# A change to a kernel

A Trainium2 kernel in raw Bass. Each change is traced through the code before it is run; then its result is given, and at the end why.

## The inputs

From the reference program:

~~~python
kernel_name = 'mk_macaron_d1_jaxref_r4_b3d023'
~~~

The reference program's inputs, by name, type and shape:

~~~text
L0_attn_x: float32 [2, 4096, 256]
L0_attn_Wk: float32 [256, 256]
L0_attn_bk: float32 [256]
L0_attn_Wv: float32 [256, 256]
L0_attn_bv: float32 [256]
L0_attn_ln_g: float32 [256]
L0_attn_ln_b: float32 [256]
L0_attn_Wo: float32 [256, 256]
L0_attn_bo: float32 [256]
L0_ffn_W_r: float32 [256, 256]
L0_ffn_W_k: float32 [256, 256]
L0_ffn_W_v: float32 [256, 256]
L0_ffn_mu_r: float32 [256]
L0_ffn_mu_k: float32 [256]
~~~

## The kernel

This version passes the check below. Parts that the changes do not touch are left out, as marked.

~~~python
from contextlib import ExitStack
import concourse.bass as bass
from concourse import mybir
F32 = mybir.dt.float32
F32R = mybir.dt.float32r
BF16 = mybir.dt.bfloat16
I32 = mybir.dt.int32
ALU = mybir.AluOpType
ACT = mybir.ActivationFunctionType
P = 128
LN_EPS = 1e-5
NORM_EPS = 1e-12
STAT = 6
def need(engine, semaphore, count):
    if isinstance(count, int) and count <= 0:
        return
    engine.wait_ge(semaphore, count)
def rounds(engine, n, before, peel, body):
    def has(done, left):
        return lambda b, d: b + d >= -2 * done and b + d < 2 * (left + 1)
# ... lines 21 to 33 left out
    return bass.AP(tensor=first.tensor, offset=first.offset,
                   ap=[list(first.ap[0]), [(c - a) * n, 2], [(b - a) * n, 2], [1, n]])
def at(j, b, d):
    return j + (b + d) // 2, (b + d) % 2
def macaron(nc, x, w_kv, w_o, w_r, w_k, w_v, columns, out):
    B, L, D = x.shape
    FC = D // P
    NT = L // P
    Q = D // 4
    CT = 4
    CW = CT * P
    NJ = NT // CT
    NP = NT // 2
    NS = B * NJ
    MS = B * NP
    assert B == 2 and D == 2 * P and L % CW == 0
    with ExitStack() as ctx:
        def sb(name, shape, dt=F32):
            return ctx.enter_context(nc.sbuf_tensor(name, shape, dt))
        def sem(name):
            return ctx.enter_context(nc.semaphore(name))
        res = sb("res", [P, B * NT * D])
        wkv = sb("wkv", [P, FC, 2 * D])
        wo = sb("wo", [P, FC, D])
        wffn = sb("wffn", [P, 3, FC, D])
        wffn_hi = sb("wffn_hi", [P, 2, FC, D], F32R)
        wffn_lo = sb("wffn_lo", [P, 2, FC, D], F32R)
        cols = sb("cols", [P, 7 * FC])
        lng, lnb = (cols[:, i * FC:(i + 1) * FC] for i in (2, 3))
        cols_less_one = sb("cols_less_one", [P, 2 * FC])
        mur_less_one, muk_less_one = (cols_less_one[:, i * FC:(i + 1) * FC] for i in range(2))
        bias = cols[:, 4 * FC:]
        bias_rest = sb("bias_rest", [P, 3 * FC])
        bias_part = sb("bias_part", [P, 2, 3 * FC], BF16)
        bias_lines = sb("bias_lines", [P, 3 * FC, P])
        bias3 = sb("bias3", [P, 3 * D], BF16)
        ones = sb("ones", [P, P], BF16)
# ... lines 71 to 76 stand in the diff
        minus_half = sb("minus_half", [P, CT])
        minus_one = sb("minus_one", [P, CT])
        eps_tile = sb("eps_tile", [P, CT])
        least = sb("least", [P, 1])
        minus_least = sb("minus_least", [P, 1])
# ... lines 82 to 88 left out
        xn = sb("xn", [P, 2, CT, D])
# ... lines 90 to 99 left out
        gating_buffers = sb("gating_buffers", [P, 2, CT * D])
        gate, gated = (gating_buffers[:, i, :].rearrange("p (t n) -> p t n", n=D) for i in range(2))
        x_st = sb("x_st", [P, CT, STAT])
        x_mv = sb("x_mv", [P, CT, 2])
        x_moments = sb("x_moments", [P, B, NT, 2])
        x_var = sb("x_var", [P, B, NT])
        x_std = sb("x_std", [P, B, NT])
        x_rstd = sb("x_rstd", [P, B, NT])
        x_shift = sb("x_shift", [P, B, NT])
# ... lines 109 to 121 stand in the diff
        kinv = sb("kinv", [P, 2, Q])
        khat = sb("khat", [P, 2, 2, D])
        bprod = xn[:, :, :, :].rearrange("p i t (c n) -> p i (t c) n", n=Q)
        rprod = gating_buffers[:, :, :].rearrange("p i (c n) -> p i c n", n=Q)
        bhalf = sb("bhalf", [P, 2, 2, D])
        rhalf = sb("rhalf", [P, 2, 2, D])
        bound = kact[:, :, :].rearrange("p b (t n) -> p b t n", n=D)
        ret = sb("ret", [P, 2, 2, D])
        normed = sb("normed", [P, 2, D])
        normedT = sb("normedT", [P, FC, 2 * P])
        bank = [ctx.enter_context(nc.psum_tensor(f"bank{i}", [P, 2, 512], F32)) for i in range(4)]
        k_ps, v_ps = bank[1][:, :, :], bank[3][:, :, :]
        transpose_banks, receptance_banks = ([bank[i][:, :, :], bank[2 - i][:, :, :]] for i in (0, 2))
        v_flat = v_ps.rearrange("p h n -> p (h n)")
        v_tok = v_ps.rearrange("p h (t n) -> p (h t) n", n=D)
        t_bank = bank[0][:, 0, :].rearrange("p (f t) -> p f t", f=FC)
        o_bank = bank[0][:, 1, :].rearrange("p (t n) -> p t n", t=2)
        keys = bank[1][:, 0, :].rearrange("p (t n) -> p t n", t=2)
        rt_bank = bank[1][:, 1, :].rearrange("p (f t) -> p f t", f=FC)
        values = [bank[2][:, b, :].rearrange("p (t n) -> p t n", t=2) for b in range(2)]
        memory = [bank[3][:, b, 0:D] for b in range(2)]
        def tiles(tile, n):
            return res[:, bass.ds(tile * D, n * D)].rearrange("p (t n) -> p t n", n=D)
        def rows(dram, b, j, n):
            return dram[b, bass.ds(j * (n * P), n * P), :].rearrange("(t p) n -> p t n", p=P)
        consts_in = sem("consts_in")
        wo_in = sem("wo_in")
        wkv_in = sem("wkv_in")
        consts_pool = sem("consts_pool")
        setup = sem("setup")
        lnb_folded = sem("lnb_folded")
        bias_lines_ready = sem("bias_lines_ready")
# ... lines 154 to 159 stand in the diff
        x_in = [sem(f"x_in{b}") for b in range(2)]
        x_out = [sem(f"x_out{b}") for b in range(2)]
        FFN_SEMS = ["st_done", "stats_done", "var_done", "rstd_done", "shift_done", "xn_done", "T_done", "carry_done", "xnT_done",
# ... lines 163 to 169 stand in the diff
        def for_tiles(name):
            return [sem(f"m_{name}{i}_done") for i in range(2)]
        bprod_done, bhalf_done, bound_done = for_tiles("bprod"), for_tiles("bhalf"), for_tiles("bound")
        rprod_done, rhalf_done, ret_done = for_tiles("rprod"), for_tiles("rhalf"), for_tiles("ret")
        upto_done, after_done = for_tiles("upto"), for_tiles("after")
        def x_ready(engine, stage, b, j):
            if stage == 0:
# ... lines 177 to 185 left out
        def bind_halves(engine, j, b, i):
            s = 2 * j + b
            engine.wait_ge(bprod_done[i], s + 1)
            need(engine, bound_done[i], s)
            p = bprod[:, i, :, :]
            engine.tensor_tensor(quarters(bhalf[:, i, 0, :]), picked(p, BIND_PLUS), picked(p, BIND_MINUS), ALU.subtract)
            engine.tensor_tensor(quarters(bhalf[:, i, 1, :]), picked(p, BIND_REST[0]), picked(p, BIND_REST[1]),
                                 ALU.add).then_inc(bhalf_done[i], 1)
        def bind_total(engine, j, b, i):
# ... lines 195 to 197 left out
            engine.tensor_tensor(bound[:, b, i, :], bhalf[:, i, 0, :], bhalf[:, i, 1, :], ALU.add).then_inc(bound_done[i], 1)
# ... lines 199 to 201 left out
        def ret_halves(engine, j, b, i):
# ... lines 203 to 207 left out
            engine.tensor_tensor(quarters(rhalf[:, i, 1, :]), picked(p, RET_REST[0]), picked(p, RET_REST[1]),
                                 ALU.add).then_inc(rhalf_done[i], 1)
        def ret_total(engine, j, b, i):
# ... lines 211 to 213 left out
            engine.tensor_tensor(ret[:, b, i, :], rhalf[:, i, 0, :], rhalf[:, i, 1, :], ALU.add).then_inc(ret_done[i], 1)
        def key_low(engine, ops, e, j, b):
            s = 2 * j + b
            engine.wait_ge(e["xkhi_done"], s + 1)
            ops.tensor_tensor(xk_lo[:, :, :], xk[:, :, :], xk_hi[:, :, :].bitcast(F32),
                              ALU.subtract).then_inc(e["xklo_done"], 1)
        @block.sync
        def _(sp):
# ... lines 222 to 228 left out
            sp.dma_start(wo[:, :, :], w_o.rearrange("(f p) n -> p f n", p=P)).then_inc(wo_in, 16)
            w_kv_rows = w_kv.rearrange("(f p) n -> p f n", p=P)
            sp.dma_start(wkv[:, :, 0:2 * Q], w_kv_rows[:, :, 0:2 * Q]).then_inc(wkv_in, 16)
            sp.dma_start(wkv[:, :, 2 * Q:3 * Q], w_kv_rows[:, :, 3 * Q:4 * Q]).then_inc(wkv_in, 16)
            sp.dma_start(wkv[:, :, 3 * Q:4 * Q], w_kv_rows[:, :, 2 * Q:3 * Q]).then_inc(wkv_in, 16)
            sp.dma_start(wkv[:, :, D:], w_kv_rows[:, :, D:]).then_inc(wkv_in, 16)
# ... lines 235 to 250 left out
            sp.wait_ge(x_out[0], 16 * NJ)
            sp.wait_ge(x_out[1], 16 * (NJ + 1))
        @block.vector
        def _(dve):
# ... lines 255 to 260 left out
            def split_weights_high():
                dve.wait_ge(consts_in, 16 * 4)
                nc.vector.tensor_scalar(cols_less_one[:, :], cols[:, 0:2 * FC], -1.0, None, ALU.add)
                nc.vector.tensor_scalar(wffn[:, 2, :, :], wffn[:, 2, :, :], 0.5, None, ALU.mult)
                own(nc.vector.tensor_copy(wffn_hi[:, :, :, :], wffn[:, 0:2, :, :]))
            def split_weights_low(first, end):
                nc.vector.tensor_tensor(wffn_lo[:, first:end, :, :], wffn[:, first:end, :, :],
                                        wffn_hi[:, first:end, :, :].bitcast(F32), ALU.subtract).then_inc(weights_ready, 1)
            def prepare_memory():
                dve.wait_ge(lnb_folded, 1)
                own(nc.vector.tensor_tensor(bias[:, 2 * FC:], v_ps[:, 0, 0:FC], bias[:, 2 * FC:], ALU.add))
                own(nc.vector.tensor_copy(bias_part[:, 0, :], bias))
                nc.vector.tensor_copy(bias_lines[:, :, 0], bias_part[:, 0, :])
                own(nc.vector.tensor_tensor(bias_rest[:, :], bias, bias_part[:, 0, :], ALU.subtract))
                own(nc.vector.tensor_copy(bias_part[:, 1, :], bias_rest[:, :]))
                nc.vector.tensor_copy(bias_lines[:, :, 32], bias_part[:, 1, :])
# ... lines 277 to 284 stand in the diff
                r_tok = receptance_banks[stage].rearrange("p h (t n) -> p (h t) n", n=D)
                def stats(j, b):
                    x_ready(dve, stage, b, j)
                    t = tiles(b * NT + j * CT, CT)
                    for i in range(CT):
                        last = nc.vector.bn_stats(st[:, b, i, :], t[:, i, :])
                    last.then_inc(e["st_done"], 1)
                def aggregate(j, b):
                    for i in range(CT):
                        last = nc.vector.bn_aggr(mv[:, b, i, :], st[:, b, i, :])
                    last.then_inc(e["stats_done"], 1)
                def difference(j, b):
                    s = 2 * j + b
                    dve.wait_ge(e["xnT_done"], s + 1)
                    need(dve, e["xr_done"], FC * s)
                    nc.vector.tensor_tensor(diff[:, :, :], xT_ps, xnT[:, b, :, 0:CW], ALU.subtract).then_inc(e["diff_done"], 1)
                def mix(j, b, f, dst, mu_less_one, read, done):
                    s = 2 * j + b
                    dve.wait_ge(e["diff_done"], s + 1)
                    for semaphore, each in read:
                        need(dve, e[semaphore], each * s)
                    nc.vector.scalar_tensor_tensor(dst[:, f, :], diff[:, f, :], mu_less_one[:, f:f + 1], xT_ps[:, f, :],
                                                   ALU.mult, ALU.add).then_inc(e[done], 1)
                def square(j, b, o):
                    s = 2 * j + b
                    dve.wait_ge(e["relu_done"], 2 * s + o + 1)
                    need(dve, e["v_done"], 2 * s)
                    nc.vector.tensor_tensor(kact[:, o, :], relu_k[:, o, :], k_ps[:, o, :], ALU.mult).then_inc(e["kact_done"], 1)
                def gating(j, b):
# ... lines 314 to 316 left out
                    need(dve, e["res_done"], s)
                    nc.vector.tensor_tensor(gated, v_tok, gate, ALU.mult).then_inc(e["gated_done"], 1)
# ... lines 319 to 322 left out
                def own_wait(s):
                    need(dve, e["shift_done"], s - 1)
                    dve.wait_ge(e["st_done"], s + 1)
# ... lines 326 to 330 left out
                def memory_stats(j, b):
                    s = 2 * j + b
                    dve.wait_ge(e["res_done"], s + 1)
                    t = tiles(b * NT + j * CT, CT)
                    for i in range(CT):
# ... lines 336 to 347 stand in the diff
                    mix_key(0, 0, 1)
                    meanwhile()
                    mix_receptance(0, 0, 0)
                    mix_receptance(0, 0, 1)
                    key_low(dve, nc.vector, e, 0, 0)
                def body(j, has):
                    for b in range(2):
                        nj, nb = at(j, b, 1)
                        mixing = has(b, 1)
                        first = not has(b, -1)
                        if has(b, -1):
                            gating(*at(j, b, -1))
# ... lines 360 to 372 left out
                        if stage == 0 and has(b, -1):
                            memory_stats(*at(j, b, -1))
                def steps():
# ... lines 376 to 378 left out
                def last_blocks():
                    dve.wait_ge(e["gate_done"], NS)
                    dve.wait_ge(e["res_done"], NS - 1)
                    for h in range(2):
                        span = slice(h * CT // 2, (h + 1) * CT // 2)
                        dve.wait_ge(e["v_done"], 2 * (NS - 1) + h + 1)
                        nc.vector.tensor_tensor(gated[:, span, :], v_tok[:, span, :], gate[:, span, :],
                                                ALU.mult).then_inc(e["gated_done"], 1)
                        dve.wait_ge(e["gated_done"], NS + h)
                        t = tiles(2 * NT - CT + h * CT // 2, CT // 2)
                        nc.vector.tensor_tensor(t, t, gated[:, span, :], ALU.add).then_inc(last_done, 1)
                return stats_of, memory_stats, first_mix, steps, last_gating, last_blocks
            def mem():
                def x_variance(n, first, end):
                    dve.wait_ge(m["x_moments_done"], 2 * (end // CT))
                    nc.vector.tensor_scalar(x_var[:, :, first:end], x_moments[:, :, first:end, 1], LN_EPS, None,
                                            ALU.add).then_inc(m["x_var_done"], 1)
                def x_scales(n, first, end):
                    dve.wait_ge(m["x_std_done"], n + 1)
                    nc.vector.reciprocal(x_rstd[:, :, first:end], x_std[:, :, first:end]).then_inc(m["x_rstd_done"], 1)
                    dve.wait_ge(m["x_rstd_done"], n + 1)
                    nc.vector.tensor_scalar(x_gain[:, :, first:end], x_rstd[:, :, first:end], 1.0, None, ALU.add)
                    nc.vector.scalar_tensor_tensor(x_shift[:, :, first:end], x_moments[:, :, first:end, 0], -1.0,
                                                   x_rstd[:, :, first:end], ALU.mult, ALU.mult).then_inc(m["x_scales_done"], 1)
                def ln_stats(j, b):
                    s = 2 * j + b
                    need(dve, m["normed_done"], s - 1)
                    for i in range(2):
                        dve.wait_ge(ret_done[i], s + 1)
                        nc.vector.bn_stats(n_st[:, b, i, :], ret[:, b, i, :]).then_inc(m["st_done"], 1)
                def ln_moments(j, b):
                    s = 2 * j + b
# ... lines 411 to 427 stand in the diff
                def key_sum(j, b):
# ... lines 429 to 436 stand in the diff
                    need(dve, m["khat_done"], s)
                    nc.vector.reciprocal(kinv[:, :, :], knorm[:, :, :]).then_inc(m["kinv_done"], 1)
                def key_unit(j, b):
                    s = 2 * j + b
                    dve.wait_ge(m["kinv_done"], s + 1)
                    dve.wait_ge(m["ksq_done"], s + 1)
                    need(dve, rprod_done[1], s - 1)
                    nc.vector.tensor_tensor(khat[:, b, :, :].rearrange("p t (c n) -> p t c n", n=Q),
                                            keys.rearrange("p t (c n) -> p t c n", n=Q),
                                            kinv[:, :, :].unsqueeze(2).to_broadcast([P, 2, 4, Q]), ALU.mult).then_inc(m["khat_done"], 1)
                def all_products(dst, b, i, of, done):
                    nc.vector.tensor_tensor(
                        dst[:, i, :, :].rearrange("p (a b) n -> p a b n", a=4),
                        of.rearrange("p (a n) -> p a n", n=Q).unsqueeze(2).to_broadcast([P, 4, 4, Q]),
                        khat[:, b, i, :].rearrange("p (b n) -> p b n", n=Q).unsqueeze(1).to_broadcast([P, 4, 4, Q]),
                        ALU.mult).then_inc(done, 1)
                def bind(j, b, i):
# ... lines 454 to 456 left out
                    need(dve, bound_done[i], s)
                    all_products(bprod, b, i, values[b][:, i, :], bprod_done[i])
                def retrieve(j, b, i):
                    s = 2 * j + b
                    need(dve, ret_done[i], s)
# ... lines 462 to 472 left out
                def store_x(j, b):
# ... lines 474 to 477 left out
                    nc.vector.tensor_tensor(t, o_bank, t, ALU.add).then_inc(m["x_done"], 1)
                def body(j, has, start_last):
                    for b in range(2):
                        behind = has(b, -1)
                        if not has(b, 1):
                            start_last()
                        if has(b, 1):
                            key_unit(*at(j, b, 1))
                            bind(*at(j, b, 1), 0)
                        retrieve(j, b, 0)
                        if behind:
                            ln_stats(*at(j, b, -1))
                        if has(b, 1):
                            bind(*at(j, b, 1), 1)
                        if behind:
                            own_stats(*at(j, b, -1))
# ... lines 494 to 508 stand in the diff
                    rounds(dve, NP, 2, 2, lambda j, has: body(j, has, start_last))
                def last_layernorm():
                    store_x(NP - 2, 1)
# ... lines 512 to 520 stand in the diff
                return x_variance, x_scales, first_bind, steps, last_layernorm, last_store
            stats_of, memory_stats, first_mix, ffn_steps, last_gating, _ = ffn(0)
            x_variance, x_scales, first_bind, mem_steps, last_layernorm, last_store = mem()
            nc.vector.memset(ones[:, :], 1.0)
            stats_of(0, 0)
            split_weights_high()
            split_weights_low(0, 1)
# ... lines 528 to 533 stand in the diff
            last_gating()
            x_scales(0, 0, NT - CT)
            memory_stats(NJ - 1, 1)
            x_variance(1, NT - CT, NT)
            first_bind()
            x_scales(1, NT - CT, NT)
            stats_of, _, first_mix, ffn_steps, _, last_blocks = ffn(1)
# ... lines 541 to 547 left out
            ffn_steps()
            last_blocks()
        @block.scalar
        def _(act):
            tables = 0
            def load_table(function):
                nonlocal tables
                need(act, table_loaded, tables)
                nc.scalar.activation(spare_act[:, :], eps_tile[:, 0:1], function).then_inc(table_loaded, 1)
                tables += 1
            def ffn(stage):
                e = ffn_sems[stage]
                xT_ps = transpose_banks[stage]
                r_tok = receptance_banks[stage].rearrange("p h (t n) -> p (h t) n", n=D)
                def evict_xT(j, b, first):
                    s = 2 * j + b
                    act.wait_ge(e["T_done"], s + 1)
                    need(act, e["diff_done"], s - 1)
                    if not first:
                        nc.scalar.copy(xnT[:, b, :, 0:1], xnT[:, b, :, CW:CW + 1]).then_inc(e["carry_done"], 1)
                        act.wait_ge(e["carry_done"], s - 1)
                    nc.scalar.copy(xnT[:, b, :, 1:CW + 1], xT_ps).then_inc(e["xnT_done"], 1)
                def normalize(j, b):
                    s = 2 * j + b
                    act.wait_ge(e["shift_done"], s + 1)
                    need(act, e["T_done"], s - 1)
                    t = tiles(b * NT + j * CT, CT)
                    for i in range(CT):
                        last = nc.scalar.activation(xn[:, b, i, :], t[:, i, :], ACT.Identity, bias=shift[:, b, i:i + 1],
                                                    scale=rstd[:, b, i:i + 1])
                    last.then_inc(e["xn_done"], 1)
                def key_high(j, b):
                    s = 2 * j + b
                    act.wait_ge(e["xk_done"], FC * (s + 1))
                    need(act, e["k_done"], 2 * s)
                    nc.scalar.copy(xk_hi[:, :, :], xk[:, :, :]).then_inc(e["xkhi_done"], 1)
                def receptance_high(j, b):
                    s = 2 * j + b
                    act.wait_ge(e["xr_done"], FC * (s + 1))
                    need(act, e["r_done"], s)
                    nc.scalar.copy(xr_hi[:, :, :], xr[:, :, :]).then_inc(e["xrhi_done"], 1)
                def relu(j, b, o):
                    s = 2 * j + b
# ... lines 591 to 596 stand in the diff
                    need(act, e["gated_done"], s)
                    nc.scalar.activation(gate, r_tok, ACT.Sigmoid).then_inc(e["gate_done"], 1)
                def first_block(before_key, after_key):
                    evict_xT(0, 0, True)
                    normalize(0, 1)
# ... lines 602 to 606 left out
                    if stage == 1:
                        load_table(ACT.Sigmoid)
                def body(j, has):
                    for b in range(2):
# ... lines 611 to 616 stand in the diff
                            normalize(1, 0)
                        if has(b, 1):
                            key_high(*at(j, b, 1))
                            receptance_high(*at(j, b, 1))
                        sigmoid(j, b)
                        if has(b, 2):
# ... lines 623 to 636 stand in the diff
                    t = tiles(b * NT + j * 2, 2)
                    for i in range(2):
                        last = nc.scalar.activation(m_xn[:, i, :], t[:, i, :], ACT.Identity, bias=x_shift[:, b, bass.ds(j * 2 + i, 1)],
                                                    scale=x_rstd[:, b, bass.ds(j * 2 + i, 1)])
                    last.then_inc(m["xn_done"], 1)
                def add_normalized(j, b):
                    t = tiles(b * NT + j * 2, 2)
                    for i in range(2):
                        last = nc.scalar.activation(t[:, i, :], t[:, i, :], ACT.Identity, bias=x_shift[:, b, bass.ds(j * 2 + i, 1)],
                                                    scale=x_gain[:, b, bass.ds(j * 2 + i, 1)])
                    last.then_inc(m["res_done"], 1)
                def evict_xT(j, b):
                    s = 2 * j + b
                    act.wait_ge(m["T_done"], s + 1)
                    need(act, m["V_done"], s)
                    nc.scalar.copy(m_xnT[:, :, :], t_bank).then_inc(m["xnT_done"], 1)
                def key_square(j, b):
# ... lines 654 to 660 stand in the diff
                    nc.scalar.activation(above[:, :, :], ksum[:, :, :], ACT.Relu, bias=minus_least[:, :]).then_inc(m["above_done"], 1)
                    act.wait_ge(m["above_done"], s + 1)
                    need(act, m["kinv_done"], s)
# ... lines 664 to 674 stand in the diff
                    act.wait_ge(m["nT_done"], s + 1)
# ... lines 676 to 681 stand in the diff
                    normalize(0, 0)
                    evict_xT(0, 0)
                    add_normalized(0, 0)
                    normalize(0, 1)
                    key_square(0, 0)
                    evict_xT(0, 1)
                    key_norm(0, 0)
                    add_normalized(0, 1)
# ... lines 690 to 695 stand in the diff
                    for b in range(2):
                        ahead, behind = has(b, 2), has(b, -2)
                        if behind:
                            ret_normalize(j - 1, b)
                        if ahead:
                            evict_xT(j + 1, b)
                        if behind:
# ... lines 703 to 706 left out
                        if has(b, -1):
                            std(*at(j, b, -1))
                        if ahead:
                            key_norm(j + 1, b)
                        if has(b, 3):
                            normalize(*at(j, b, 3))
                def steps():
                    rounds(act, NP, 2, 2, body)
                def last_but_one():
                    evict_nT(NP - 1, 0)
                def last_layernorm():
                    std(NP - 1, 1)
                    ret_normalize(NP - 1, 1)
                    evict_nT(NP - 1, 1)
# ... lines 721 to 727 stand in the diff
            act.wait_ge(bias_rows_ready, 1)
            nc.scalar.copy(bias3[:, 0:2 * Q], v_flat[:, 0:2 * Q])
            nc.scalar.copy(bias3[:, 2 * Q:3 * Q], v_flat[:, 3 * Q:4 * Q])
            nc.scalar.copy(bias3[:, 3 * Q:4 * Q], v_flat[:, 2 * Q:3 * Q])
            nc.scalar.copy(bias3[:, D:], v_flat[:, D:3 * D]).then_inc(bias_rows_ready, 1)
# ... lines 733 to 739 stand in the diff
            first_block(last_but_one, last_layernorm)
            ffn_steps()
        @block.gpsimd
        def _(pool):
            def prepare():
# ... lines 745 to 750 stand in the diff
                nc.gpsimd.memset(minus_half[:, :], -0.5)
                nc.gpsimd.memset(minus_one[:, :], -1.0)
                nc.gpsimd.memset(eps_tile[:, :], LN_EPS)
                nc.gpsimd.memset(least[:, :], NORM_EPS ** 2)
                nc.gpsimd.memset(minus_least[:, :], -NORM_EPS ** 2)
                nc.gpsimd.iota(pos[:, :], pattern=[[P, NT]], base=1, channel_multiplier=1).then_inc(consts_pool, 1)
# ... lines 757 to 764 left out
            def ffn(stage):
                e = ffn_sems[stage]
                xT_ps = transpose_banks[stage]
                r_tok = receptance_banks[stage].rearrange("p h (t n) -> p (h t) n", n=D)
                def inverse_std(j, b):
                    s = 2 * j + b
                    pool.wait_ge(e["stats_done"], s + 1)
                    need(pool, e["xn_done"], s - 1)
                    nc.gpsimd.tensor_tensor(minus_mean[:, b, :], mv[:, b, :, 0], minus_one[:, :], ALU.mult)
                    nc.gpsimd.tensor_tensor(rstd[:, b, :], mv[:, b, :, 1], eps_tile[:, :], ALU.add).then_inc(e["var_done"], 1)
                    pool.wait_ge(e["var_done"], s + 1)
                    nc.gpsimd.tensor_tensor(rstd[:, b, :], rstd[:, b, :], minus_half[:, :], ALU.pow).then_inc(e["rstd_done"], 1)
                    pool.wait_ge(e["rstd_done"], s + 1)
                    nc.gpsimd.tensor_tensor(shift[:, b, :], minus_mean[:, b, :], rstd[:, b, :], ALU.mult).then_inc(e["shift_done"], 1)
                def receptance_low(j, b):
                    s = 2 * j + b
                    pool.wait_ge(e["xrhi_done"], s + 1)
                    nc.gpsimd.tensor_tensor(xr_lo[:, :, :], xr[:, :, :], xr_hi[:, :, :].bitcast(F32),
                                            ALU.subtract).then_inc(e["xrlo_done"], 1)
                def residual(j, b):
                    s = 2 * j + b
                    pool.wait_ge(e["gated_done"], s + 1)
                    t = tiles(b * NT + j * CT, CT)
                    nc.gpsimd.tensor_tensor(t, t, gated, ALU.add).then_inc(e["res_done"], 1)
                def first_block():
                    receptance_low(0, 0)
                    inverse_std(1, 0)
                def body(j, has):
                    for b in range(2):
                        if has(b, 3):
                            inverse_std(*at(j, b, 3))
                        if has(b, -1):
                            residual(*at(j, b, -1))
                        if has(b, 1):
                            key_low(pool, nc.gpsimd, e, *at(j, b, 1))
                            receptance_low(*at(j, b, 1))
                def steps():
                    rounds(pool, NJ, 1, 2, body)
                    if stage == 0:
                        residual(NJ - 1, 1)
                return inverse_std, first_block, steps
            def mem():
# ... lines 807 to 810 left out
                def body(j, has):
                    for b in range(2):
                        if has(b, -1):
                            ret_sum(nc.gpsimd, *at(j, b, -1), 1)
                        if has(b, 1):
                            bind_sum(nc.gpsimd, *at(j, b, 1), 0)
                        ret_sum(nc.gpsimd, j, b, 0)
                        if has(b, 1):
                            bind_sum(nc.gpsimd, *at(j, b, 1), 1)
                rounds(pool, NP, 2, 2, body)
            inverse_std, first_block, ffn_steps = ffn(0)
            inverse_std(0, 0)
            inverse_std(0, 1)
            first_block()
            ffn_steps()
            mem()
            inverse_std, first_block, ffn_steps = ffn(1)
            inverse_std(0, 0)
            inverse_std(0, 1)
            ret_sum(nc.gpsimd, NP - 1, 1, 1)
            first_block()
            ffn_steps()
        @block.tensor
        def _(pe):
            def fold_bias():
                pe.wait_ge(consts_in, 16 * 4)
                pe.wait_ge(wo_in, 16)
                for o in range(FC):
                    for f in range(FC):
                        last = nc.tensor.matmul(v_ps[:, 0, o:o + 1], wo[:, f, o * P:(o + 1) * P], lnb[:, f:f + 1],
                                                start=f == 0, stop=f == FC - 1)
                last.then_inc(lnb_folded, 1)
            def bias_rows():
                pe.wait_ge(bias_lines_ready, 1)
# ... lines 845 to 850 stand in the diff
                for f in range(FC):
                    for w, v in ((high, f_high), (low, f_high), (high, f_low)):
                        last = nc.tensor.matmul(out_ap, w(f), v(f), start=k == 0, stop=k == n - 1)
                        k += 1
                return last
            def ffn(stage):
                e = ffn_sems[stage]
                xT_ps = transpose_banks[stage]
                r_tok = receptance_banks[stage].rearrange("p h (t n) -> p (h t) n", n=D)
                def transposes(j, b):
                    s = 2 * j + b
                    pe.wait_ge(e["xn_done"], s + 1)
                    need(pe, e["xnT_done"], s)
                    need(pe, e["xr_done"], FC * s)
                    for f in range(FC):
                        for i in range(CT):
                            last = nc.tensor.transpose(xT_ps[:, f, i * P:(i + 1) * P], xn[:, b, i, f * P:(f + 1) * P], ident[:, :])
                    last.then_inc(e["T_done"], 1)
                def key(j, b):
                    s = 2 * j + b
                    pe.wait_ge(e["xklo_done"], s + 1)
                    need(pe, e["kact_done"], 2 * s)
# ... lines 873 to 876 left out
                def by_token(dst, x, w, first=0, end=CT):
                    for i in range(first, end):
                        for f in range(FC):
                            last = nc.tensor.matmul(dst[:, i, :], x[:, f, i * P:(i + 1) * P], wffn[:, w, f, :],
                                                    start=f == 0, stop=f == FC - 1)
                    return last
                def receptance(j, b):
                    s = 2 * j + b
                    pe.wait_ge(e["xrlo_done"], s + 1)
                    need(pe, e["gate_done"], s)
                    for i in range(CT):
                        last = parts(r_tok[:, i, :],
                                     lambda f: xr_hi[:, f, i * P:(i + 1) * P], lambda f: xr_lo[:, f, i * P:(i + 1) * P],
                                     lambda f: wffn_hi[:, 1, f, :], lambda f: wffn_lo[:, 1, f, :])
                    last.then_inc(e["r_done"], 1)
                def value(j, b):
                    s = 2 * j + b
                    pe.wait_ge(e["kact_done"], 2 * s + 2)
                    need(pe, e["gated_done"], s)
                    by_token(v_tok, kact, 2, 0, CT // 2).then_inc(e["v_done"], 1)
                    by_token(v_tok, kact, 2, CT // 2, CT).then_inc(e["v_done"], 1)
                def body(j, has):
                    for b in range(2):
                        first = not has(b, -1)
                        key(j, b)
                        if stage == 0 and first:
                            pe.wait_ge(weights_ready, 2)
                        if stage == 1 and first:
                            pe.wait_ge(m["x_done"], MS)
# ... lines 906 to 911 stand in the diff
                def steps():
                    rounds(pe, NJ, 1, 2, body)
                return transposes, steps
            def mem(ffn_transposes):
                def transposes(j, b):
                    s = 2 * j + b
                    pe.wait_ge(m["xn_done"], s + 1)
                    need(pe, m["xnT_done"], s)
                    for f in range(FC):
                        for i in range(2):
                            last = nc.tensor.transpose(t_bank[:, f, i * P:(i + 1) * P], m_xn[:, i, f * P:(f + 1) * P], ident[:, :])
                    last.then_inc(m["T_done"], 1)
                def project(dst, col, done):
                    for i in range(2):
                        for f in range(FC):
                            nc.tensor.matmul(dst[:, i, :], m_xnT[:, f, i * P:(i + 1) * P], wkv[:, f, col:col + D],
                                             start=f == 0, stop=False)
                        last = nc.tensor.matmul(dst[:, i, :], ones[:, :], bias3[:, col:col + D], start=False, stop=True)
                    last.then_inc(done, 1)
                def project_keys(j, b):
                    s = 2 * j + b
                    pe.wait_ge(m["xnT_done"], s + 1)
                    need(pe, m["khat_done"], s)
                    project(keys, 0, m["K_done"])
                def project_values(j, b):
                    s = 2 * j + b
                    need(pe, bprod_done[1], s - 1)
# ... lines 939 to 949 left out
                def ret_transposes(j, b):
                    s = 2 * j + b
                    pe.wait_ge(m["normed_done"], s + 1)
                    need(pe, m["normedT_done"], s)
                    for f in range(FC):
                        for i in range(2):
                            last = nc.tensor.transpose(rt_bank[:, f, i * P:(i + 1) * P], normed[:, i, f * P:(f + 1) * P], ident[:, :])
                    last.then_inc(m["nT_done"], 1)
                def output(j, b):
                    s = 2 * j + b
                    pe.wait_ge(m["normedT_done"], s + 1)
                    need(pe, m["x_done"], s)
                    for i in range(2):
                        for f in range(FC):
                            nc.tensor.matmul(o_bank[:, i, :], normedT[:, f, i * P:(i + 1) * P], wo[:, f, :],
                                             start=f == 0, stop=False)
# ... lines 966 to 972 stand in the diff
                    project_keys(0, b)
                    if b == 0:
                        pe.wait_ge(ffn_sems[0]["gate_done"], NS)
                    project_values(0, b)
# ... lines 977 to 979 left out
                def body(j, has):
                    for b in range(2):
                        sum_upto(j, b, 0)
                        if has(b, -1):
                            sum_after(*at(j, b, -1), 1)
# ... lines 985 to 1004 left out
            transposes, ffn_steps = ffn(0)
# ... lines 1006 to 1012 left out
            transposes, ffn_steps = ffn(1)
# ... lines 1014 to 1043 left out
~~~

## The check

Each version is built for the chip and then run in the instruction-level simulator with its race detector on. The run must end, and the outputs must be finite and agree with the reference within bounds. A version can fail by a data race, a semaphore race, a deadlock, NaN or inf, wrong values, a read of memory that it has not written, or a refusal by the build. The simulator fills memory that was never written with NaN and refuses most reads of bytes that still belong to an earlier tile.

## Change 1, to the kernel above

~~~diff
--- before.py
+++ after.py
@@ -71,6 +71,7 @@
         ident = sb("ident", [P, P])
         upto = sb("upto", [P, P])
         after = sb("after", [P, P])
+        mean_of = sb("mean_of", [P, P])
         zeros = sb("zeros", [P, D])
         pos = sb("pos", [P, NT], I32)
         eps_pos = sb("eps_pos", [P, NT])
@@ -109,13 +110,11 @@
         x_gain = sb("x_gain", [P, B, NT])
         n_st = sb("n_st", [P, 2, 2, STAT])
         n_mv = sb("n_mv", [P, 2, 2, 2])
-        n_var = sb("n_var", [P, 2, 2])
         n_std = sb("n_std", [P, 2, 2])
         n_rstd = sb("n_rstd", [P, 2, 2])
-        n_shift = sb("n_shift", [P, 2, 2])
         m_xn = sb("m_xn", [P, 2, D])
         m_xnT = sb("m_xnT", [P, FC, 2 * P])
-        ksq = sb("ksq", [P, 2, D])
+        ksq = sb("ksq", [P, 2, Q, 4])
         ksum = sb("ksum", [P, 2, Q])
         above = sb("above", [P, 2, Q])
         knorm = sb("knorm", [P, 2, Q])
@@ -154,6 +153,8 @@
         bias_rows_ready = sem("bias_rows_ready")
         weights_ready = sem("weights_ready")
         mem_ready = sem("mem_ready")
+        wo_scaled = sem("wo_scaled")
+        wo_mean = sem("wo_mean")
         shift_zeroed = sem("shift_zeroed")
         table_loaded = sem("table_loaded")
         last_done = sem("last_done")
@@ -163,7 +164,7 @@
                     "diff_done", "xk_done", "xkhi_done", "xklo_done", "xr_done", "xrhi_done", "xrlo_done", "k_done",
                     "relu_done", "kact_done", "r_done", "gate_done", "v_done", "gated_done", "res_done"]
         ffn_sems = [{n: sem(f"f{i}_{n}") for n in FFN_SEMS} for i in range(2)]
-        MEM_SEMS = ["x_st_done", "x_mv_done", "x_moments_done", "x_var_done", "x_std_done", "x_rstd_done", "x_scales_done", "st_done", "mv_done", "var_done", "std_done", "rstd_done", "scales_done", "xn_done", "T_done", "xnT_done",
+        MEM_SEMS = ["x_st_done", "x_mv_done", "x_moments_done", "x_var_done", "x_std_done", "x_rstd_done", "x_scales_done", "st_done", "mv_done", "std_done", "rstd_done", "xn_done", "T_done", "xnT_done",
                     "res_done", "K_done", "V_done", "ksq_done", "ksum_done", "above_done", "knorm_done",
                     "kinv_done", "khat_done", "normed_done", "nT_done", "normedT_done", "O_done", "x_done"]
         m = {n: sem(f"m_{n}") for n in MEM_SEMS}
@@ -277,8 +278,12 @@
                 nc.vector.tensor_tensor(bias_lines[:, :, 64], bias_rest[:, :], bias_part[:, 1, :],
                                         ALU.subtract).then_inc(bias_lines_ready, 1)
                 for f in range(FC):
-                    nc.vector.tensor_scalar(wo[:, f, :], wo[:, f, :], lng[:, f:f + 1], None, ALU.mult)
-                nc.vector.tensor_scalar(eps_pos[:, :], pos[:, :], LN_EPS, None, ALU.mult).then_inc(mem_ready, 1)
+                    nc.vector.tensor_scalar(wo[:, f, :], wo[:, f, :], lng[:, f:f + 1], None, ALU.mult).then_inc(wo_scaled, 1)
+                nc.vector.tensor_scalar(eps_pos[:, :], pos[:, :], LN_EPS, None, ALU.mult)
+            def centre_output_weights():
+                dve.wait_ge(wo_mean, 1)
+                for f in range(FC):
+                    nc.vector.tensor_tensor(wo[:, f, :], wo[:, f, :], v_flat[:, 3 * D:4 * D], ALU.subtract).then_inc(mem_ready, 1)
             def ffn(stage):
                 e = ffn_sems[stage]
                 xT_ps = transpose_banks[stage]
@@ -336,12 +341,11 @@
                         last = nc.vector.bn_stats(x_st[:, i, :], t[:, i, :])
                     last.then_inc(m["x_st_done"], 1)
                     dve.wait_ge(m["x_st_done"], s + 1)
+                    need(dve, m["x_moments_done"], s)
                     nc.vector.memset(spare[:, :], 0.0)
                     for i in range(CT):
                         last = nc.vector.bn_aggr(x_mv[:, i, :], x_st[:, i, :])
                     last.then_inc(m["x_mv_done"], 1)
-                    dve.wait_ge(m["x_mv_done"], s + 1)
-                    nc.vector.tensor_copy(x_moments[:, b, bass.ds(j * CT, CT), :], x_mv[:, :, :]).then_inc(m["x_moments_done"], 1)
                 def first_mix(meanwhile):
                     difference(0, 0)
                     mix_key(0, 0, 0)
@@ -411,17 +415,9 @@
                     for i in range(2):
                         last = nc.vector.bn_aggr(n_mv[:, b, i, :], n_st[:, b, i, :])
                     last.then_inc(m["mv_done"], 1)
-                def ln_variance(j, b):
-                    dve.wait_ge(m["mv_done"], 2 * j + b + 1)
-                    nc.vector.tensor_tensor(n_var[:, b, :], n_mv[:, b, :, 1], eps_pos[:, bass.ds(j * 2, 2)],
-                                            ALU.add).then_inc(m["var_done"], 1)
                 def ln_inverse(j, b):
                     dve.wait_ge(m["std_done"], 2 * j + b + 1)
                     nc.vector.reciprocal(n_rstd[:, b, :], n_std[:, b, :]).then_inc(m["rstd_done"], 1)
-                def ln_scales(j, b):
-                    dve.wait_ge(m["rstd_done"], 2 * j + b + 1)
-                    nc.vector.scalar_tensor_tensor(n_shift[:, b, :], n_mv[:, b, :, 0], -1.0, n_rstd[:, b, :],
-                                                   ALU.mult, ALU.mult).then_inc(m["scales_done"], 1)
                 def own_stats(j, b):
                     dve.wait_ge(m["st_done"], 2 * (2 * j + b) + 2)
                     nc.vector.memset(spare[:, :], 0.0)
@@ -429,8 +425,7 @@
                     s = 2 * j + b
                     dve.wait_ge(m["ksq_done"], s + 1)
                     need(dve, m["above_done"], s)
-                    nc.vector.tensor_reduce(ksum[:, :, :], ksq[:, :, :].rearrange("p t (c n) -> p t n c", n=Q),
-                                            mybir.AxisListType.X, ALU.add).then_inc(m["ksum_done"], 1)
+                    nc.vector.tensor_reduce(ksum[:, :, :], ksq[:, :, :, :], mybir.AxisListType.X, ALU.add).then_inc(m["ksum_done"], 1)
                 def key_inverse(j, b):
                     s = 2 * j + b
                     dve.wait_ge(m["knorm_done"], s + 1)
@@ -494,15 +489,11 @@
                             ln_moments(*at(j, b, -1))
                         if has(b, 2):
                             key_sum(j + 1, b)
-                        if behind:
-                            ln_variance(*at(j, b, -1))
                         if has(b, -3):
                             store_x(*at(j, b, -3))
                         if behind:
                             ln_inverse(*at(j, b, -1))
                         retrieve(j, b, 1)
-                        if behind:
-                            ln_scales(*at(j, b, -1))
                         if has(b, 2):
                             key_inverse(j + 1, b)
                 def steps(start_last):
@@ -512,9 +503,7 @@
                     ln_stats(NP - 1, 1)
                     own_stats(NP - 1, 1)
                     ln_moments(NP - 1, 1)
-                    ln_variance(NP - 1, 1)
                     ln_inverse(NP - 1, 1)
-                    ln_scales(NP - 1, 1)
                     store_x(NP - 1, 0)
                 def last_store():
                     store_x(NP - 1, 1)
@@ -528,6 +517,7 @@
             stats_of(0, 1)
             first_mix(prepare_memory)
             split_weights_low(1, 2)
+            centre_output_weights()
             stats_of(1, 0)
             ffn_steps()
             x_variance(0, 0, NT - CT)
@@ -591,6 +581,10 @@
                     act.wait_ge(e["k_done"], 2 * s + o + 1)
                     need(act, e["kact_done"], 2 * s)
                     nc.scalar.activation(relu_k[:, o, :], k_ps[:, o, :], ACT.Relu).then_inc(e["relu_done"], 1)
+                def keep_moments(j, b):
+                    s = 2 * j + b
+                    act.wait_ge(m["x_mv_done"], s + 1)
+                    nc.scalar.copy(x_moments[:, b, bass.ds(j * CT, CT), :], x_mv[:, :, :]).then_inc(m["x_moments_done"], 1)
                 def sigmoid(j, b):
                     s = 2 * j + b
                     act.wait_ge(e["r_done"], s + 1)
@@ -611,6 +605,8 @@
                         first = not has(b, -1)
                         if has(b, 2) and not first:
                             normalize(j + 1, b)
+                        if stage == 0 and has(b, -2):
+                            keep_moments(j - 1, b)
                         relu(j, b, 0)
                         relu(j, b, 1)
                         if first:
@@ -623,14 +619,17 @@
                             evict_xT(j + 1, b, False)
                 def steps():
                     rounds(act, NJ, 1, 2, body)
-                return normalize, first_block, steps
+                return normalize, keep_moments, first_block, steps
             def mem():
                 def x_std_of(n, first, end):
                     act.wait_ge(m["x_var_done"], n + 1)
                     nc.scalar.activation(x_std[:, :, first:end], x_var[:, :, first:end], ACT.Sqrt).then_inc(m["x_std_done"], 1)
                 def std(j, b):
-                    act.wait_ge(m["var_done"], 2 * j + b + 1)
-                    nc.scalar.activation(n_std[:, b, :], n_var[:, b, :], ACT.Sqrt).then_inc(m["std_done"], 1)
+                    act.wait_ge(m["mv_done"], 2 * j + b + 1)
+                    for i in range(2):
+                        last = nc.scalar.activation(n_std[:, b, i:i + 1], n_mv[:, b, i, 1:2], ACT.Sqrt,
+                                                    bias=eps_pos[:, bass.ds(j * 2 + i, 1)])
+                    last.then_inc(m["std_done"], 1)
                 def normalize(j, b):
                     s = 2 * j + b
                     need(act, m["T_done"], s)
@@ -654,7 +653,8 @@
                     s = 2 * j + b
                     act.wait_ge(m["K_done"], s + 1)
                     need(act, m["ksum_done"], s)
-                    nc.scalar.activation(ksq[:, :, :], keys, ACT.Square).then_inc(m["ksq_done"], 1)
+                    nc.scalar.activation(ksq[:, :, :, :].rearrange("p t n c -> p t c n"), keys.rearrange("p t (c n) -> p t c n", n=Q),
+                                         ACT.Square).then_inc(m["ksq_done"], 1)
                 def key_norm(j, b):
                     s = 2 * j + b
                     act.wait_ge(m["ksum_done"], s + 1)
@@ -664,11 +664,10 @@
                     nc.scalar.activation(knorm[:, :, :], above[:, :, :], ACT.Sqrt, bias=least[:, :]).then_inc(m["knorm_done"], 1)
                 def ret_normalize(j, b):
                     s = 2 * j + b
-                    act.wait_ge(m["scales_done"], s + 1)
+                    act.wait_ge(m["rstd_done"], s + 1)
                     need(act, m["nT_done"], s)
                     for i in range(2):
-                        last = nc.scalar.activation(normed[:, i, :], ret[:, b, i, :], ACT.Identity, bias=n_shift[:, b, i:i + 1],
-                                                    scale=n_rstd[:, b, i:i + 1])
+                        last = nc.scalar.activation(normed[:, i, :], ret[:, b, i, :], ACT.Identity, scale=n_rstd[:, b, i:i + 1])
                     last.then_inc(m["normed_done"], 1)
                 def evict_nT(j, b):
                     s = 2 * j + b
@@ -676,6 +675,7 @@
                     need(act, m["O_done"], s)
                     nc.scalar.copy(normedT[:, :, :], rt_bank).then_inc(m["normedT_done"], 1)
                 def first_keys():
+                    keep_moments(NJ - 1, 0)
                     load_table(ACT.Sqrt)
                     x_std_of(0, 0, NT - CT)
                     act.wait_ge(m["x_scales_done"], 1)
@@ -690,6 +690,7 @@
                     key_square(0, 1)
                     key_norm(0, 1)
                     normalize(1, 0)
+                    keep_moments(NJ - 1, 1)
                     x_std_of(1, NT - CT, NT)
                     act.wait_ge(m["x_scales_done"], 2)
                 def body(j, has):
@@ -721,7 +722,7 @@
                 return first_keys, ret_normalize, steps, last_but_one, last_layernorm
             act.wait_ge(consts_pool, POOL_CONSTS)
             load_table(ACT.Sigmoid)
-            normalize, first_block, ffn_steps = ffn(0)
+            normalize, keep_moments, first_block, ffn_steps = ffn(0)
             first_keys, ret_normalize, mem_steps, last_but_one, last_layernorm = mem()
             normalize(0, 0)
             first_block(lambda: None, lambda: None)
@@ -733,7 +734,7 @@
             ffn_steps()
             first_keys()
             mem_steps()
-            normalize, first_block, ffn_steps = ffn(1)
+            normalize, _, first_block, ffn_steps = ffn(1)
             normalize(0, 0)
             ret_normalize(NP - 1, 0)
             act.wait_ge(shift_zeroed, 1)
@@ -745,6 +746,7 @@
                 nc.gpsimd.memset(ident[:, :], 0.0)
                 nc.gpsimd.memset(upto[:, :], 1.0)
                 nc.gpsimd.memset(after[:, :], 1.0)
+                nc.gpsimd.memset(mean_of[:, :], 1.0 / D)
                 nc.gpsimd.memset(zeros[:, :], 0.0)
                 nc.gpsimd.memset(bias_lines[:, :, :], 0.0)
                 nc.gpsimd.memset(xnT[:, :, :, 0:1], 0.0)
@@ -845,6 +847,10 @@
                 for c in range(3 * FC):
                     last = nc.tensor.transpose(v_flat[:, c * P:(c + 1) * P], bias_lines[:, c, :], ident[:, :])
                 last.then_inc(bias_rows_ready, 1)
+                pe.wait_ge(wo_scaled, FC)
+                for f in range(FC):
+                    last = nc.tensor.matmul(v_flat[:, 3 * D:4 * D], mean_of[:, :], wo[:, f, :], start=f == 0, stop=f == FC - 1)
+                last.then_inc(wo_mean, 1)
             def parts(out_ap, high, low, f_high, f_low):
                 n = 3 * FC
                 k = 0
@@ -906,6 +912,7 @@
                         receptance(j, b)
                         if stage == 0 and first:
                             pe.wait_ge(bias_rows_ready, 2)
+                            pe.wait_ge(mem_ready, FC)
                         value(j, b)
                         if has(b, 2):
                             transposes(j + 1, b)
@@ -966,7 +973,7 @@
                         last = nc.tensor.matmul(o_bank[:, i, :], ones[:, :], bias3[:, 2 * D:], start=False, stop=True)
                     last.then_inc(m["O_done"], 1)
                 pe.wait_ge(wkv_in, 16 * 4)
-                pe.wait_ge(mem_ready, 1)
+                pe.wait_ge(mem_ready, FC)
                 pe.wait_ge(ffn_sems[0]["kact_done"], FC * NS)
                 for b in range(2):
                     transposes(0, b)
~~~

### Trace

1. The hunks, in order.
 - `mean_of` [P,P] is new in SBUF. `n_var` and `n_shift` go. `ksq` becomes [P,2,Q,4], the same size.
 - Semaphores `wo_scaled` and `wo_mean` are new. `var_done` and `scales_done` go.
 - DVE `prepare_memory`: the scalings of `wo` increment `wo_scaled`, and `eps_pos` increments nothing. `centre_output_weights` waits for `wo_mean`, subtracts `v_flat[:, 3*D:4*D]` and increments `mem_ready` FC times.
 - `memory_stats` loses its copy to `x_moments` and gains `need(dve, m["x_moments_done"], s)`.
 - `ln_variance` and `ln_scales` go, and `key_sum` reads `ksq` directly.
 - ACT gains `keep_moments`, called in the stage 0 body and twice in `first_keys`. `std` takes its bias from `eps_pos`. `key_square` writes permuted. `ret_normalize` has no bias.
 - Pool sets `mean_of`. PE adds FC matmuls after the bias transposes, and waits for `mem_ready` FC at two places.

2. Arithmetic of the centring. D = 256, FC = 2. The matmul gives sum over f and k of wo[k,f,n]/256 on each output partition, the column mean over all 256 rows. The identity (x - mean(x)) W = x (W - colmean W) holds, and rstd is a factor per token. Dropping `n_shift` therefore keeps the value. The bias rows go into `bias3` separately and are untouched.

3. Order around `wo`. DVE scales after `lnb_folded`, so PE has finished reading it. PE waits for `wo_scaled` 2, and DVE then waits for `wo_mean` 1, so its reads of the scaled `wo` are covered. PE `value(0,0)` overwrites `v_tok` only after `mem_ready` 2, that is, after both subtractions. Both new waits find their counts: 2 increments each of `wo_scaled` and `mem_ready`. Does PE block DVE here? `wo_scaled` follows `bias_lines_ready` on DVE with no wait between, so this part moves on.

4. `mean_of` readiness. Pool's memset stands before the `iota` that increments `consts_pool`. PE's wait on `bias_lines_ready` depends on DVE work on `bias_lines`; the Pool wait preceding it is in lines left out. `ident` comes from the same routine and is already read by the transposes just before. The lines that would settle it are not all printed.

5. Bank use. `v_flat[:, 768:1024]` is the second 2 KiB bank of `bank[3]`, columns 256 to 511. ACT's `nc.scalar.copy(bias3[:, D:], v_flat[:, D:3 * D])` reads columns 0 to 255 of that bank after `bias_rows_ready` 1. PE increments that semaphore before its new matmuls. Does anything order the ACT read against the PE write? No printed wait does. The PSUM page of the Trainium skill makes the unit of collision bank by quadrant, not address. This is a possible conflict; the bytes are disjoint, and ACT reaches the copies only after `first_block`. The DVE read in the centring has the same open relation to the ACT read.

6. `ksq`. The write view is p t c n over storage p t n c, and the reduce over the innermost 4 sums over c. Counts are 2*4*64 on both sides. The old reduce over `p t n c` gave the same sum.

7. `std` on ACT. `n_mv[:, b, i, 1:2]` with bias `eps_pos[:, 2j+i]` gives sqrt(var + eps*pos), as before. `mv_done` is a DVE increment long after `eps_pos`, and VectorE is a strict FIFO. DVE overwriting `n_mv` two steps later follows `normed_done` at s-1 in `ln_stats`, which follows `std`.

8. `keep_moments` in the stage 0 loop. At slot s = 2j+b, ACT keeps index s-2, which waits for `x_mv_done` >= s-1. DVE ran `memory_stats(s-2)` at the end of slot s-1. DVE's `memory_stats(s-1)` at the end of slot s needs `x_moments_done` >= s-1, that is the keep of s-2, which ACT does before `relu(s,0)`. For s = 2: keep(0) follows `memory_stats(0)` of slot 1, then `memory_stats(1)` passes with count 1. A middle slot behaves alike. The last slot NS-1 keeps NS-3, leaving the count at NS-2.

9. The tail after the loop. DVE `x_variance(0, 0, NT-CT)` waits for 2*(NJ-1) = NS-2, which is met. ACT enters `first_keys`: `keep_moments(NJ - 1, 0)` waits for `x_mv_done` NS-1, met by DVE slot NS-1, and brings the count to NS-1. ACT then computes `x_std` 0, and DVE's `x_scales(0, ...)` passes. DVE `memory_stats(NJ-1, 1)` needs NS-1, met.

10. Next on DVE is `x_variance(1, NT - CT, NT)`. Its line is `dve.wait_ge(m["x_moments_done"], 2 * (end // CT))`, with end = NT, so the count is 2*NJ = NS. The only increment that can bring it from NS-1 to NS is `keep_moments(NJ - 1, 1)`. On ACT that call stands after `key_square(0, 0)`, `key_norm(0, 0)`, `key_square(0, 1)`, `key_norm(0, 1)` and `normalize(1, 0)`.

11. Can ACT pass `key_norm(0, 0)`? It begins `act.wait_ge(m["ksum_done"], s + 1)`, here 1. `ksum_done` is incremented only in DVE's `key_sum`, a function local to `mem()`. The main sequence reaches `mem()` work through `x_variance`, `x_scales`, `first_bind`, the steps, `last_layernorm` and `last_store`. The first two are printed and hold no `key_sum`. `first_bind()` comes after `x_variance(1, NT - CT, NT)` in DVE's stream, and the rest later still. So `ksum_done` is 0 while DVE sits at the wait for NS.

12. Cross-check with numbers, L = 4096: NT = 32, NJ = 8, NS = 16. After ACT's first keep in `first_keys` the count is 15. DVE waits for 16. ACT waits for `ksum_done` 1 at `key_norm(0,0)`. Neither Pool nor PE increments either semaphore. Before the change DVE made its own copy and increment inside `memory_stats`, so the count NS was there already. The result does not turn on timing.

13. Weighing. The unordered bank sharing of step 5 comes earlier but needs an overlap. The cycle of steps 10 and 11 is met on every schedule: DVE waits for the last moments copy, queued on ACT behind a wait for DVE's first key sum. The forecast is a deadlock at the start of the memory phase.

Verdict before the run: it deadlocks (chance of passing: 3 in 100).

### Result

The version failed with a data race.

~~~text
PsumBankConflict: PSUM bank conflict (core 0): Activation READ(bank3) and the earlier DVE READ(bank3) both use PSUM bank 7, partitions 0-31, and nothing orders them: the earlier instruction is DVE instruction #42 and engine Activation is only synchronized with DVE instructions through #38.
Prior Instruction I-214 : DVE TensorTensor out=[dt.float32@wo_set+256:[[512, 128], [1, 256]]] in=[dt.float32@wo_set+256:[[512, 128], [1, 256]], dt.float32@bank3_set+768:[[1024, 128], [1, 256]]] op=AluOpType.subtract  update:S[mem_ready]++1
Current Instruction I-1658 : ACT TensorCopy out=[dt.bfloat16@bias3_set+256:[[768, 128], [1, 512]]] in=[dt.float32@bank3_set+256:[[1024, 128], [1, 512]]]  update:S[bias_rows_ready]++1
~~~

## Trying a fix

Step 5 found it: I-1658 is ACT's copy into `bias3[:, D:]`, I-214 the centring subtract, both reading bank 7. The mean matmuls must follow `bias_rows_ready` 2, already awaited before `value`. Steps 10 and 11 hold too: the last `keep_moments` must precede `key_norm(0, 0)`.

~~~diff
--- before.py
+++ after.py
@@ -686,4 +686,5 @@
                     key_square(0, 0)
                     evict_xT(0, 1)
+                    keep_moments(NJ - 1, 1)
                     key_norm(0, 0)
                     add_normalized(0, 1)
@@ -691,5 +692,4 @@
                     key_norm(0, 1)
                     normalize(1, 0)
-                    keep_moments(NJ - 1, 1)
                     x_std_of(1, NT - CT, NT)
                     act.wait_ge(m["x_scales_done"], 2)
@@ -848,8 +848,4 @@
                     last = nc.tensor.transpose(v_flat[:, c * P:(c + 1) * P], bias_lines[:, c, :], ident[:, :])
                 last.then_inc(bias_rows_ready, 1)
-                pe.wait_ge(wo_scaled, FC)
-                for f in range(FC):
-                    last = nc.tensor.matmul(v_flat[:, 3 * D:4 * D], mean_of[:, :], wo[:, f, :], start=f == 0, stop=f == FC - 1)
-                last.then_inc(wo_mean, 1)
             def parts(out_ap, high, low, f_high, f_low):
                 n = 3 * FC
@@ -913,4 +909,9 @@
                         if stage == 0 and first:
                             pe.wait_ge(bias_rows_ready, 2)
+                            pe.wait_ge(wo_scaled, FC)
+                            for f in range(FC):
+                                last = nc.tensor.matmul(v_flat[:, 3 * D:4 * D], mean_of[:, :], wo[:, f, :],
+                                                        start=f == 0, stop=f == FC - 1)
+                            last.then_inc(wo_mean, 1)
                             pe.wait_ge(mem_ready, FC)
                         value(j, b)
~~~

The ACT copies now precede PE's mean matmuls, which precede DVE's subtracts, which precede `value(0, 0)`. DVE waits for `wo_mean` after its work for `key(0, 0)` and `receptance(0, 0)`, so no printed cycle appears. The last moments copy needs only `x_scales_done` 1 and `res_done` NS on DVE's side, so `x_variance(1, ...)` can pass before the first `key_sum`. The left-out start-up lines and a further hidden race are the remaining risks. Chance of passing: 84 in 100.

The patched version passed the check.

The run confirms that no race and no deadlock remains; it tests no hunk alone, and the patched version was not run on a chip. It cures both faults, but `centre_output_weights` and `stats_of(1, 0)` now wait behind `receptance(0, 0)`. "must follow" is too strong: the bank would also be safe if the matmuls and DVE's subtracts had both finished before the first `bias_rows_ready` increment. Moving the matmuls alone to that place would leave DVE's read unordered against ACT's. "needs only" omits `x_std_done` 1 and `x_moments_done` NS-1. No further place shows.

## Why change 1 failed

The deciding rule is in the PSUM page of the Trainium skill: two engines that touch one bank and quadrant must be ordered, even for two reads of disjoint columns. Before the change DVE did not read this bank here, and PE's `value` waited for `bias_rows_ready` 2.

For the second fault the rule is that a wait must not depend on work queued behind it. Before the change DVE made the last moments copy itself.

A chip would be harmed when the accesses overlap: the PSUM page measured a ScalarE read with a VectorE read at `PSUM_COLLISION` and mostly wrong data.

The trace in hindsight. Step 5 left two relations open, PE's write and DVE's read, each against ACT's read; the message confirms the second. No printed wait orders the first either, but parts of PE's start-up and of ACT's `first_block` are left out, and no run reported that pair. Step 13 then set both aside because the conflict "needs an overlap". An overlap is what it takes for harm on a chip, not for a failure of the check: the detector reports a pair that "nothing orders". The copies stand in setup, before stage 0's `ffn_steps()`, while the deadlock lies after it, so the race is met first. The check to finish was whether any wait orders DVE's new read against those copies.

The deadlock of steps 10 to 12 holds in the printed code, though the failing run stopped before it. The patched version moves the last `keep_moments` ahead of `key_norm(0, 0)`, and its run ends.

Step 7 leaned on the FIFO for `eps_pos`; issue order alone is not completion, but ACT waits for `mv_done`, an increment on a later DVE compute instruction, and that covers the write. Many waited DVE instructions also stand between its write and `mv_done`.

To carry over. When a new matmul result is parked in unused columns of a PSUM bank that another engine still reads or writes, check for a chain of waits that orders every new access by a different engine before or after that engine's access. Rank an unordered pair by where it stands in the program, not by whether the accesses seem likely to overlap.
